# A change to a kernel

A Trainium2 kernel in raw Bass. Each change is traced through the code before it is run; then its result is given, and at the end why.

## The inputs

From the reference program:

~~~python
kernel_name = 'mk_audio_tower_d1_tok_audfeat2048_r4_e97e9c'
~~~

The reference program's inputs, by name, type and shape:

~~~text
x: float32 [128, 375, 512]
L0_attn_Wq: float32 [512, 512]
L0_attn_Wk: float32 [128, 512]
L0_attn_Wv: float32 [128, 512]
L0_attn_Wo: float32 [512, 512]
L0_ffn_gate_w: float32 [512, 8]
L0_ffn_w1: float32 [8, 512, 448]
L0_ffn_w2: float32 [8, 448, 512]
L0_ffn_w3: float32 [8, 512, 448]
L0_ffn_sw1: float32 [512, 448]
L0_ffn_sw2: float32 [448, 512]
L0_ffn_sw3: float32 [512, 448]
L0_ffn_expert_bias: float32 [8]
~~~

## The kernel

This version passes the check below. Parts that the changes do not touch are left out, as marked.

~~~python
from contextlib import ExitStack
import concourse.bass as bass
from concourse import mybir
F32 = mybir.dt.float32
F32R = mybir.dt.float32r
BF16 = mybir.dt.bfloat16
I32 = mybir.dt.int32
U32 = mybir.dt.uint32
ALU = mybir.AluOpType
ACT = mybir.ActivationFunctionType
AX = mybir.AxisListType
P = 128
PASSES = ((0, 0), (0, 1), (1, 0))
EPS = 1e-5
GROUP_TILES = 3
GROUP = GROUP_TILES * P
class Signal:
    def __init__(self, sem, per=1, batches=None):
        self.sem, self.per, self.batches = sem, per, batches
    def at(self, batch, k=None):
        j, off = batch
        if self.batches and isinstance(j, int) and 2 * j + off >= self.batches:
            j, off, k = 0, self.batches - 1, None
        value = 2 * self.per * j + (self.per * off + (self.per if k is None else k))
        return max(value, 0) if isinstance(value, int) else value
# ... lines 26 to 28 left out
    def of(self, batch):
        return self.sems[batch[1] % 2]
    def at(self, batch):
        value = 16 * self.per * batch[0] + 16 * self.per * (batch[1] // 2 + 1)
        return max(value, 0) if isinstance(value, int) else value
def back(batch, k):
    return (batch[0], batch[1] - k)
def audio_tower(nc, x, wq, wk, wv, wo, gate_w, w1, w2, w3, sw1, sw2, sw3, expert_bias, cos, sin, out):
    NB, C3, D = x.shape
    C = C3 // 3
    E, _, HID = w1.shape
    HD = 64
    NH = wq.shape[0] // HD
    NKV = wk.shape[0] // HD
    G = NH // NKV
    QKV = (NH + 2 * NKV) * HD
    QK = (NH + NKV) * HD
    KC = D // P
    HC = 4
# ... lines 48 to 51 left out
    ENTRY = 2
    NOWHERE = 1 << 22
    TILES = (2 * TOKENS - E) // P + E
    TRIPLES, PAIRS = (TILES - E) // 3, E
# ... lines 56 to 59 left out
    LAG = 3
    VW = HD + 1
    assert NB % 2 == 0 and D == 512 and HW * HC == HID and NH == 8 and NKV == 2
    REGIONS = -(-(E * CAP + GROUP) // P) * P
    routed = nc.dram_tensor("routed_entries", (REGIONS, ENTRY), F32).ap()
    normed = nc.dram_tensor("normed_rows", (TOKENS, D), F32).ap()
    with ExitStack() as ctx:
        def sem(name):
            return ctx.enter_context(nc.semaphore(name))
        def sbuf(name, shape, dt=F32, where=ctx):
            return where.enter_context(nc.sbuf_tensor(name, shape, dt))
# ... lines 71 to 74 left out
        ps = ctx.enter_context(nc.psum_tensor("ps", [P, 8, 512], F32))
        ident = sbuf("ident", [P, P])
        base = sbuf("base", [P, E])
        T = GROUP_TILES
        early = sbuf("early", [P, 2 * KC * HID])
        weights_raw = sbuf("weights_raw", [P, KC, D])
        entries = [sbuf(f"entries{p}", [P, T, ENTRY]) for p in range(2)]
        rows = [sbuf(f"rows{i}", [P, D]) for i in range(T)]
# ... lines 83 to 87 left out
        first_row = sbuf("first_row", [1, E])
        tiles_f = sbuf("tiles_f", [1, E])
        whole = sbuf("whole", [1, E])
        whole_i = sbuf("whole_i", [1, E], I32)
        spare = sbuf("spare", [1, 1])
        spare_i = sbuf("spare_i", [1, 1], I32)
        sums = [sbuf(f"sums{q}", [1, 2, 2 * E]) for q in range(2)]
        kinds = sbuf("kinds", [1, 2, E + 1])
        skip = sbuf("skip", [1, 2, E])
        THIRD = 16
        ONE_THIRD = float((1 << THIRD) // 3 + 1)
        assert TILES * ((1 << THIRD) // 3 + 1) < 1 << 24
        assert 2 * 3 * D + D == 2 * KC * HID
        raws = (early[:, 0:KC * HID].rearrange("p (k h) -> p k h", k=KC),
# ... lines 102 to 115 stand in the diff
        w2s = resident("w2s", [P, HC, D])
        TAIL = HID - 3 * P
        assert 2 * TAIL == P and HC == 4
        cos_t = sbuf("cos_t", [P, HD], F32, tower)
        sin_t = sbuf("sin_t", [P, HD], F32, tower)
        bias_t = sbuf("bias_t", [P, E], F32, tower)
        iota8 = sbuf("iota8", [P, E], F32, tower)
        tri = sbuf("tri", [P, P], BF16, tower)
        ones16 = sbuf("ones16", [P, P], BF16, tower)
        mhalf = sbuf("mhalf", [P, 1], F32, tower)
        tokf = sbuf("tokf", [P, 1], F32, tower)
        X = [early[:, p * 3 * D:(p + 1) * 3 * D].rearrange("p (a d) -> p a d", a=3) for p in range(2)]
        xn = early[:, 6 * D:7 * D]
# ... lines 129 to 135 stand in the diff
        x_scaled, qk_hi, qk_lo = signal("x_scaled"), signal("qk_hi"), signal("qk_lo")
        blanked = sem("blanked")
        QS = 1.0 / float(C) ** 0.25
        with ExitStack() as c0:
            EVEN = C // 16 * 16
            q_in, kv_in, o_in, w1_in, w3_in, w2_in, small_in, rest_in = (
                c0.enter_context(nc.semaphore(n)) for n in
                ("q_in", "kv_in", "o_in", "w1_in", "w3_in", "w2_in", "small_in", "rest_in"))
            s_const, s_const2, s_pe, s_hi, s_lo, s_set, s_empty = (
                c0.enter_context(nc.semaphore(n)) for n in
# ... lines 146 to 291 left out
        h2 = pair("h2", [P, D])
        y = pair("y", [P, D])
        yT = parts("yT", [P, KC, P])
        th = one("th", [P, HID])
        ga = one("ga", [P, HID])
        gb = one("gb", [P, HID])
        hT = parts("hT", [P, HC, P])
        h3 = pair("h3", [P, D])
        nl, ex, se, rse = one("nl", [P, 1]), one("ex", [P, E]), one("se", [P, 1]), one("rse", [P, 1])
        sc, met, v8, i8 = one("sc", [P, E]), one("met", [P, E]), one("v8", [P, E]), one("i8", [P, E], U32)
        i2 = one("i2", [P, 2])
        oh = one("oh", [P, 2, E])
        m16 = one("m16", [P, E], BF16)
        junk = one("junk", [P, E])
        posb = one("posb", [P, E])
        slotf = one("slotf", [P, 2])
        slot = pair("slot", [P, 2], I32)
        entry = [pair(f"entry{k}_", [P, ENTRY]) for k in range(2)]
        h3_out, y_out = (dma_signal(n) for n in ("h3_out", "y_out"))
        scattered = dma_signal("scattered", 2)
        wo_ps, xT_ps, vT_ps, eT_ps = signal("wo_ps"), signal("xT_ps"), signal("vT_ps"), signal("eT_ps", KC)
        q_ps, yT_ps, kv_ps = signal("q_ps"), signal("yT_ps"), signal("kv_ps")
        up_ps, qk_ps, rT_ps, hT_ps = signal("up_ps", 2), signal("qk_ps", KC), signal("rT_ps"), signal("hT_ps")
        s_ps, o_ps, pv_ps, aT_ps = signal("s_ps", 2), signal("o_ps"), signal("pv_ps", 2), signal("aT_ps")
        rank_ps, dn_ps = signal("rank_ps"), signal("dn_ps")
        xT_hi, vT_hi, yT_hi, v_sb, th_sb = (signal(n) for n in ("xT_hi", "vT_hi", "yT_hi", "v_sb", "th_sb"))
        ex_sb, e_sb, qkT_hi, hT_hi = signal("ex_sb"), signal("e_sb", KC), signal("qkT_hi"), signal("hT_hi")
# ... lines 319 to 324 left out
        rope_sb, nl_sb, ga_sb, gb_sb = signal("rope_sb", 3), signal("nl_sb"), signal("ga_sb"), signal("gb_sb")
        qkT_lo, hT_lo, pick, m16_sb = signal("qkT_lo"), signal("hT_lo"), signal("pick", 12), signal("m16_sb")
        rden_sb, attn_sb, rz_sb = signal("rden_sb", 2), signal("attn_sb", 2), signal("rz_sb")
        e_lo = signal("e_lo", KC)
        h3_sb, aT_lo, place = signal("h3_sb"), signal("aT_lo"), signal("place", 5)
# ... lines 330 to 332 left out
        def alone(eng):
            eng.sem_inc(past, 1)
# ... lines 335 to 352 left out
        RANKS = D - 2 * E
        CAPF = 50.0
        TANH = 1.0 / (16.0 * CAPF)
        with nc.Block() as block:
            @block.sync
            def _(sp):
# ... lines 359 to 361 left out
                def load(b):
# ... lines 363 to 366 left out
                    src = x[n] if isinstance(n, int) else x[bass.ds(n, 1)].rearrange("o c d -> (o c) d")
                    sp.dma_start(X[b[1] % 2][0:C, :, :],
                                 src.rearrange("(a c) d -> c a d", a=3)).then_inc(x_in.of(b), 16)
                def first_weights():
# ... lines 371 to 377 left out
                    for side in range(2):
                        sp.dma_start(raws[2][side * TAIL:(side + 1) * TAIL, 3, :],
                                     w2[0, 3 * P:HID, :]).then_inc(w_in[2].of((0, 0)), 16)
                def step(t, has, n):
                    f, g = back(t, 2), back(t, 3)
                    if n == NB:
                        first_weights()
                    if has(-1):
                        load(back(t, -1))
                    if has(2):
# ... lines 388 to 403 stand in the diff
            def _(pe):
                def turn(bank, src):
                    for k in range(KC):
                        last = nc.tensor.transpose(ps[:, bank, k * C:(k + 1) * C], src[0:C, k * P:(k + 1) * P],
                                                   ident[0:C, 0:C])
                    return last
                def step(t, has, n):
# ... lines 411 to 415 left out
                    def scores(i):
# ... lines 417 to 425 left out
                        for n_, (b, c) in enumerate(PASSES):
                            last = nc.tensor.matmul(ps[:, (i + 1) % 2, :], qk[b][0:C, 0, i * P:(i + 1) * P],
                                                    qk[c][0:C, 1, :], start=(n_ == 0), stop=(n_ == 2))
                        last.then_inc(qk_ps.sem, 1)
                    def turn_weights(j):
# ... lines 431 to 434 left out
                        for i in range(KC):
                            last = nc.tensor.transpose(ps[:, j % 2, i * P:(i + 1) * P], e[:, i, j * P:(j + 1) * P],
                                                       ident[:])
                        last.then_inc(eT_ps.sem, 1)
# ... lines 439 to 441 left out
                    def attend(kv):
                        pe.wait_ge(p_sb.sem, p_sb.at(f, kv + 1))
                        for j in range(G):
                            last = nc.tensor.matmul(ps[0:C, 7 - kv, j * VW:(j + 1) * VW],
# ... lines 446 to 451 stand in the diff
                    if has(3):
                        pe.wait_ge(tanh_sb.sem, tanh_sb.at(f))
                        product(pe, ps[0:C, 7, 0:HID], yT, w3s, P, 0, HID, yT_lo.sem, yT_lo.at(g)).then_inc(up_ps.sem, 1)
# ... lines 455 to 457 left out
                    if has(0):
                        pe.wait_ge(x_in.of(t), x_in.at(t))
                        pe.wait_ge(qkT_lo.sem, qkT_lo.at(f))
                        for k in range(KC):
                            last = nc.tensor.transpose(ps[:, 2, k * C:(k + 1) * C],
                                                       X[p][0:C, 2, k * P:(k + 1) * P], ident[0:C, 0:C])
                        last.then_inc(vT_ps.sem, 1)
                    if has(1):
                        pe.wait_ge(xn_sb.sem, xn_sb.at(a))
                        pe.wait_ge(place.sem, place.at(back(g, 1)))
                        turn(3, xn).then_inc(xT_ps.sem, 1)
                    if has(2):
                        pe.wait_ge(v_sb.sem, v_sb.at(f))
                        pe.wait_ge(gb_sb.sem, gb_sb.at(g))
                        attend(0)
                        pe.wait_ge(ga_sb.sem, ga_sb.at(g))
                        attend(1)
                    if has(1):
# ... lines 476 to 481 stand in the diff
                        for k in range(3):
                            nc.tensor.transpose(ps[:, 2, k * C:(k + 1) * C], gb[0:C, k * P:(k + 1) * P],
                                                ident[0:C, 0:C])
                        nc.tensor.transpose(ps[0:TAIL, 2, 3 * C:4 * C], gb[0:C, 3 * P:HID],
                                            ident[0:C, 0:C]).then_inc(hT_ps.sem, 1)
# ... lines 487 to 502 left out
                    if has(3):
                        pe.wait_ge(attn_sb.sem, attn_sb.at(f))
                        pe.wait_ge(hT_hi.sem, hT_hi.at(g))
                        for part in range(2):
                            for k in range(3):
                                down_part(k, part)
                        pe.wait_ge(hT_lo.sem, hT_lo.at(g))
                        for part in range(2):
                            down_part(3, part)
# ... lines 512 to 523 stand in the diff
                        pe.wait_ge(hT_lo.sem, hT_lo.at(g))
                        if has(0):
                            pe.wait_ge(vT_sb.sem, vT_sb.at(t))
                        for k in range(NH // 2 + 1):
                            last = nc.tensor.transpose(ps[:, 2 + k // 4, (k % 4) * C:(k % 4 + 1) * C],
                                                       rc[0:C, k * P:(k + 1) * P], ident[0:C, 0:C])
                        last.then_inc(rT_ps.sem, 1)
# ... lines 531 to 541 left out
                    if has(1):
# ... lines 543 to 546 left out
                        for kv in range(NKV):
                            r = slice(kv * HD, (kv + 1) * HD)
                            for i, (b, c) in enumerate(PASSES):
                                last = nc.tensor.matmul(ps[0:C, 5 + 2 * kv, 0:G * C], qkT[b][r, NH // 2, :],
# ... lines 551 to 564 left out
            def _(act):
# ... lines 566 to 576 left out
                def step(t, has, n):
# ... lines 578 to 614 left out
                    if has(0):
# ... lines 616 to 621 left out
                        for i in range(KC):
                            nc.scalar.activation(e[:, i, :], e[:, i, :], ACT.Copy,
                                                 scale=rz[:, i:i + 1]).then_inc(e_norm.sem, 1)
# ... lines 625 to 640 left out
                    if has(0):
# ... lines 642 to 645 left out
                        nc.scalar.activation(vT[0][:, :, :], vT_full[:, :, :], ACT.Copy).then_inc(vT_hi.sem, 1)
# ... lines 647 to 651 left out
                    if has(1):
                        act.wait_ge(rT_ps.sem, rT_ps.at(a))
                        act.wait_ge(s_ps.sem, s_ps.at(f))
                        nc.scalar.activation(qkT[0][:, 0:4, :], ps[:, 2, 0:4 * C].rearrange("p (k c) -> p k c", k=4),
# ... lines 656 to 661 stand in the diff
                    if has(1):
                        soften(0)
                    if has(0):
                        act.wait_ge(o_ps.sem, o_ps.at(t))
                        act.wait_ge(h2_sb.sem, h2_sb.at(f))
                        nc.scalar.activation(h[p][0:C, :], ps[0:C, 0, :], ACT.Copy).then_inc(h_sb.sem, 1)
# ... lines 668 to 682 stand in the diff
                            nc.vector.tensor_reduce(negmax[:, i:i + 1], ps[:, (i + 1) % 2, :], AX.X, ALU.max,
                                                    negate=True).then_inc(max_sb.sem, 1)
                    def weights_lo(j):
                        dve.wait_ge(e_hi.sem, e_hi.at(t, j + 1))
                        dve.wait_ge(o_ps.sem, o_ps.at(a))
                        nc.vector.tensor_tensor(e_cut[1][:, j, :], ps[:, j % 2, :], e_cut[0][:, j, :].bitcast(F32),
                                                ALU.subtract).then_inc(e_lo.sem, 1)
                    def normalise(kv):
# ... lines 691 to 693 left out
                        nc.vector.reciprocal(rd_v, av[:, :, HD]).then_inc(rden_sb.sem, 1)
                        dve.wait_ge(rden_sb.sem, rden_sb.at(f, kv + 1))
                        dve.wait_ge(aT_ps.sem, aT_ps.at(g))
                        nc.vector.tensor_tensor(attn[0:C, kv * G:(kv + 1) * G, :], av[:, :, 0:HD],
                                                rd_v[:, :, None].to_broadcast([C, G, HD]),
                                                ALU.mult).then_inc(attn_sb.sem, 1)
                    def chosen(ins):
                        ins.then_inc(pick.sem, 1)
                        c[0] += 1
                        dve.wait_ge(pick.sem, pick.at(g, c[0]))
# ... lines 704 to 709 stand in the diff
                        dve.wait_ge(st1_sb.sem, st1_sb.at(a))
                        alone(dve)
                        nc.vector.bn_aggr(ag1[0:C, :], st1[0:C, :]).then_inc(ag1_sb.sem, 1)
                    if has(3):
                        dve.wait_ge(th_sb.sem, th_sb.at(g))
# ... lines 715 to 719 left out
                    if has(1):
                        dve.wait_ge(rs1_sb.sem, rs1_sb.at(a))
# ... lines 722 to 745 stand in the diff
                    if has(0):
                        dve.wait_ge(e_sb.sem, e_sb.at(t))
                        dve.wait_ge(e_norm.sem, e_norm.at(a))
                        nc.vector.reciprocal(rz[:, :], total[:, :]).then_inc(rz_sb.sem, 1)
# ... lines 750 to 776 stand in the diff
                    if has(1):
                        dve.wait_ge(rT_ps.sem, rT_ps.at(f))
# ... lines 779 to 782 left out
                        nc.vector.tensor_tensor(rc[0:C, :].rearrange("p (h d) -> p h d", h=heads),
                                                flat.rearrange("p (h d) -> p h d", h=heads),
                                                cos_t[0:C, None, :].to_broadcast([C, heads, HD]),
                                                ALU.mult).then_inc(rope_sb.sem, 1)
# ... lines 787 to 805 left out
                    if has(2):
                        dve.wait_ge(rs2_sb.sem, rs2_sb.at(f))
                        dve.wait_ge(y_out.of(back(f, 2)), y_out.at(back(f, 2)))
                        nc.vector.tensor_scalar(y[pf][0:C, :], h2[pf][0:C, :], ag2[0:C, 0:1], rs2[0:C, :],
                                                ALU.subtract, ALU.mult).then_inc(y_sb.sem, 1)
                    if has(1):
                        dve.wait_ge(qkT_hi.sem, qkT_hi.at(a))
                        nc.vector.tensor_tensor(qkT[1][:, 0:4, :], ps[:, 2, 0:4 * C].rearrange("p (k c) -> p k c", k=4),
# ... lines 814 to 877 stand in the diff
                then(nc.vector.tensor_copy(sums[0][:, :, E:2 * E], kinds[:, :, 0:E]))
                upto = running(2)
                then(nc.vector.tensor_scalar(skip[:, 0, :], triples, -float(GROUP), float(CAP), ALU.mult, ALU.add))
                then(nc.vector.tensor_tensor(skip[:, 1, :], kinds[:, 0, 1:E + 1], triples, ALU.subtract))
                then(nc.vector.tensor_scalar(skip[:, 1, :], skip[:, 1, :], float(GROUP), float(CAP), ALU.mult, ALU.add))
# ... lines 883 to 903 left out
            def _(pool):
# ... lines 905 to 922 left out
                def step(t, has, n):
# ... lines 924 to 926 left out
                    if has(0):
# ... lines 928 to 930 left out
                        nc.gpsimd.tensor_tensor(out=vT[1][:, :, 0:C], in0=vT_full[:, :, :],
                                                in1=vT[0][:, :, 0:C].bitcast(F32),
                                                op=ALU.subtract).then_inc(vT_lo.sem, 1)
                    if has(1):
                        pool.wait_ge(rope_sb.sem, rope_sb.at(a))
                        pool.wait_ge(rT_ps.sem, rT_ps.at(f))
                        alone(pool)
                        nc.gpsimd.tensor_tensor(out=rc[0:C, :], in0=rc[0:C, :], in1=rsn[0:C, :],
# ... lines 939 to 944 stand in the diff
                            alone(pool)
                        cut_scores(back(t, -1))
                    if has(3):
                        if n == LAG:
                            pool.wait_ge(blanked, 16)
                        pool.wait_ge(pick.sem, pick.at(g))
                        pool.wait_ge(place.sem, place.at(g))
# ... lines 952 to 959 left out
                for i in range(T):
                    nc.gpsimd.indirect_dma_start(
                        rows[i][:], None, normed, bass.IndirectOffsetOnAxis(
                            ap=entries[0][:, i, 0:1].bitcast(I32), axis=0),
                        bounds_check=pool.to_reg(TOKENS - 1), oob_is_err=False).then_inc(rows_in[i], 16)
        tower.close()
        with ExitStack() as c2:
            def pair(name, shape, dt=F32):
                return [sbuf(f"{name}{p}", shape, dt, c2) for p in range(2)]
            FULL = 3
            BLOCKS = FULL + 1
            assert 2 * TAIL == P and T == 3
# ... lines 972 to 978 stand in the diff
            th, ga, vb = (sbuf(n, [P, GROUP], F32, c2) for n in ("eth", "ega", "evb"))
            gb = pair("egb", [P, GROUP])
            uT = [sbuf("uT_hi", [P, BLOCKS, GROUP], F32R, c2), sbuf("uT_lo", [P, FULL, GROUP], F32R, c2)]
            res = [sbuf(f"res{i}", [P, D], F32, c2) for i in range(T)]
            def tiles(name, per=1):
# ... lines 984 to 993 stand in the diff
                return 2 if isinstance(j, int) and off >= TRIPLES else T
            def tile_of(group, i):
# ... lines 996 to 1020 left out
            with nc.Block() as block:
                @block.sync
                def _(sp):
                    def at(table, group):
                        n = 2 * group[0] + group[1]
                        return table[0:1, n:n + 1] if isinstance(n, int) else table[0:1, bass.ds(n, 1)]
# ... lines 1027 to 1136 left out
                def _(act):
                    def split_up(group, n):
                        act.wait_ge(w_in[n].of(group), w_in[n].at(group))
                        act.wait_ge(u_ps.sem, u_ps.at(block_of(back(group, 2), FULL)))
                        nc.scalar.activation(W13[group[1] % 2][0][:, :, n * HID:(n + 1) * HID], raws[n][:],
                                             ACT.Copy).then_inc(w_hi[n].sem, 1)
# ... lines 1143 to 1146 left out
                    def scale_rows(group, i):
                        act.wait_ge(rows_in[i], landed(group))
                        nc.scalar.activation(rows[i][:], rows[i][:], ACT.Copy,
                                             scale=entries[group[1] % 2][:, i, 1:2]).then_inc(scaled.sem, 1)
# ... lines 1151 to 1154 left out
                    def tanh(group, c, n=P):
# ... lines 1156 to 1159 left out
                        nc.scalar.activation(th[0:n, 0:m], ps[0:n, 2 + 2 * (c % 2), 0:m], ACT.Tanh,
                                             scale=0.5).then_inc(th_sb.sem, 1)
# ... lines 1162 to 1165 left out
                    def small_end(group, after, left):
                        tanh(group, 3, TAIL)
                        act.wait_ge(gb_sb.sem, gb_sb.at(back(block_of(group, FULL), BLOCKS)))
                        nc.scalar.activation(vb[0:TAIL, 0:P * size(group)], ps[TAIL:P, 4, 0:P * size(group)], ACT.Copy).then_inc(vb_sb.sem, 1)
# ... lines 1170 to 1172 left out
                        if left:
                            rows_hi(after, 1)
                            split_down(after)
                            if size(after) > 2:
                                rows_hi(after, 2)
# ... lines 1178 to 1187 stand in the diff
                        if size(group) == 2:
                            tanh(group, 0)
                            if left:
                                split_up(after, 0)
# ... lines 1192 to 1220 left out
                def _(dve):
# ... lines 1222 to 1229 left out
                    def split_up(group, n):
                        part = slice(n * HID, (n + 1) * HID)
                        w = W13[group[1] % 2]
                        dve.wait_ge(w_hi[n].sem, w_hi[n].at(group))
                        nc.vector.tensor_tensor(w[1][:, :, part], raws[n][:], w[0][:, :, part].bitcast(F32),
                                                ALU.subtract).then_inc(w_lo[n].sem, 1)
# ... lines 1236 to 1267 left out
                    def inner_lo(group, c):
# ... lines 1269 to 1274 left out
                        else:
                            nc.vector.tensor_tensor(uT[0][TAIL:P, c, 0:m], gb[c % 2][0:TAIL, 0:m],
                                                    uT[0][0:TAIL, c, 0:m].bitcast(F32),
                                                    ALU.subtract).then_inc(uT_lo.sem, 1)
# ... lines 1279 to 1281 left out
                        dve.wait_ge(added.sem, added.at(earlier(group, i)))
                        nc.vector.tensor_copy(res[i][:], ps[:, RES_BANK[i], :]).then_inc(res_sb.sem, 1)
                    def work(group, first, left):
# ... lines 1285 to 1292 stand in the diff
                            split_down(group)
                        for c in range(FULL):
                            gate(group, c)
                            if left and c < 2 and size(group) == 2:
# ... lines 1297 to 1385 left out
~~~

## The check

Each version is built for the chip and then run in the instruction-level simulator with its race detector on. The run must end, and the outputs must be finite and agree with the reference within bounds. A version can fail by a data race, a semaphore race, a deadlock, NaN or inf, wrong values, a read of memory that it has not written, or a refusal by the build. The simulator fills memory that was never written with NaN and refuses most reads of bytes that still belong to an earlier tile.

## Change 1, to the kernel above

~~~diff
--- before.py
+++ after.py
@@ -102,14 +102,22 @@
                 early[:, KC * HID:2 * KC * HID].rearrange("p (k h) -> p k h", k=KC), weights_raw[:, :, :])
         def pair_of(name, per=1):
             return DmaSignal(*(sem(f"{name}_{p}") for p in range(2)), per)
+        mixed = sbuf("mixed", [P, 2 * KC * 2 * HID], F32R)
+        assert 2 * KC * QKV + 2 * KC * P == 2 * KC * 2 * HID
+        first_up = [mixed[:, q * KC * 2 * HID:(q + 1) * KC * 2 * HID].rearrange("p (k h) -> p k h", k=KC) for q in range(2)]
         entries_in = pair_of("entries_in")
         rows_in = [sem(f"rows_in_{i}") for i in range(T)]
         w_in = [pair_of("w_in0"), pair_of("w_in1", 2), pair_of("w_in2", 3)]
         tables = sem("tables")
+        scaled = Signal(sem("t_scaled"))
+        w_hi, w_lo = ([Signal(sem(f"{part}{n}")) for n in range(3)] for part in ("w_hi", "w_lo"))
         tower = ctx.enter_context(ExitStack())
         def resident(name, shape):
             return (sbuf(name + "_hi", shape, F32R, tower), sbuf(name + "_lo", shape, F32R, tower))
-        wqkv = resident("wqkv", [P, KC, QKV])
+        wqkv = [mixed[:, q * KC * QKV:(q + 1) * KC * QKV].rearrange("p (k h) -> p k h", k=KC) for q in range(2)]
+        TAIL_OF_WQKV = 2 * KC * QKV
+        vT = [mixed[:, TAIL_OF_WQKV + q * KC * P:TAIL_OF_WQKV + q * KC * P + KC * C].rearrange("p (k c) -> p k c", k=KC)
+              for q in range(2)]
         woT = resident("woT", [P, KC, D])
         w1g = resident("w1g", [P, KC, HG])
         w3s = resident("w3s", [P, KC, HID])
@@ -129,7 +137,6 @@
         qk_high = [sbuf(f"qk_high{p}", [P, 2, D], F32R, tower) for p in range(2)]
         qk_low = sbuf("qk_low", [P, 2, D], F32R, tower)
         vaug = sbuf("vaug", [P, NKV, VW], F32, tower)
-        vT = [sbuf(f"vT_{part}", [P, KC, C], F32R, tower) for part in ("high", "low")]
         BLANK = next(n for n in range(120, 0, -1) if REGIONS // P % n == 0)
         blank = sbuf("blank", [P, BLANK, ENTRY], F32, tower)
         x_in = dma_signal("x_in")
@@ -388,16 +395,17 @@
                         sp.wait_ge(y_sb.sem, y_sb.at(f))
                         alone(sp)
                         sp.dma_start(rows_of(normed, f), y[f[1] % 2][0:C, :]).then_inc(y_out.of(f), 16)
+                    if n == NB + LAG - 1:
+                        for b in ((0, NB - 2), (0, NB - 1)):
+                            sp.wait_ge(y_out.of(b), y_out.at(b))
+                            sp.wait_ge(scattered.of(b), scattered.at(b))
+                        sp.dma_start(entries[0][:], routed[0:GROUP, :].rearrange(
+                            "(p i) c -> p i c", p=P)).then_inc(entries_in.of((0, 0)), 16)
                     if has(3):
                         sp.wait_ge(h3_sb.sem, h3_sb.at(g))
                         alone(sp)
                         sp.dma_start(rows_of(out, g), h3[g[1] % 2][0:C, :]).then_inc(h3_out.of(g), 16)
                 each_step(sp, step)
-                for b in ((0, NB - 2), (0, NB - 1)):
-                    sp.wait_ge(y_out.of(b), y_out.at(b))
-                    sp.wait_ge(scattered.of(b), scattered.at(b))
-                sp.dma_start(entries[0][:], routed[0:GROUP, :].rearrange(
-                    "(p i) c -> p i c", p=P)).then_inc(entries_in.of((0, 0)), 16)
                 for b in ((0, NB - 2), (0, NB - 1)):
                     sp.wait_ge(h3_out.of(b), h3_out.at(b))
             @block.tensor
@@ -446,6 +454,14 @@
                                                     prob[0:C, kv, j * C:(j + 1) * C], vaug[0:C, kv, :],
                                                     start=True, stop=True)
                         last.then_inc(pv_ps.sem, 1)
+                    def rank():
+                        pe.wait_ge(m16_sb.sem, m16_sb.at(g))
+                        pe.wait_ge(aT_lo.sem, aT_lo.at(f))
+                        nc.tensor.matmul(ps[0:C, 3, RANKS:RANKS + E], tri[0:C, 0:C], m16[0:C, :],
+                                         start=True, stop=True)
+                        nc.tensor.matmul(ps[:, 3, RANKS + E:RANKS + 2 * E], ones16[0:C, :], m16[0:C, :],
+                                         start=True, stop=True).then_inc(rank_ps.sem, 1)
+                    end = n == NB + LAG - 1
                     if has(0):
                         scores(0)
                         scores(1)
@@ -476,6 +492,8 @@
                         pe.wait_ge(yT_lo.sem, yT_lo.at(g))
                         pe.wait_ge(xT_hi.sem, xT_hi.at(a))
                         product(pe, ps[0:C, 4, :], xT, wqkv, P, 0, D, xT_lo.sem, xT_lo.at(a)).then_inc(q_ps.sem, 1)
+                    if end:
+                        rank()
                     if has(3):
                         pe.wait_ge(gb_sb.sem, gb_sb.at(g))
                         pe.wait_ge(vT_sb.sem, vT_sb.at(t))
@@ -512,12 +530,8 @@
                         for k in range(3):
                             last = down_part(k, 0, c=1, last=(k == 2))
                         last.then_inc(dn_ps.sem, 1)
-                        pe.wait_ge(m16_sb.sem, m16_sb.at(g))
-                        pe.wait_ge(aT_lo.sem, aT_lo.at(f))
-                        nc.tensor.matmul(ps[0:C, 3, RANKS:RANKS + E], tri[0:C, 0:C], m16[0:C, :],
-                                         start=True, stop=True)
-                        nc.tensor.matmul(ps[:, 3, RANKS + E:RANKS + 2 * E], ones16[0:C, :], m16[0:C, :],
-                                         start=True, stop=True).then_inc(rank_ps.sem, 1)
+                        if not end:
+                            rank()
                     if has(1):
                         pe.wait_ge(rope_add.sem, rope_add.at(a))
                         pe.wait_ge(aT_lo.sem, aT_lo.at(f))
@@ -656,6 +670,12 @@
                                              ACT.Copy)
                         nc.scalar.activation(qkT[0][:, 4, :], ps[:, 3, 0:C], ACT.Copy).then_inc(qkT_hi.sem, 1)
                     if has(2):
+                        if n == NB + LAG - 2:
+                            act.wait_ge(kv_ps.sem, kv_ps.at((0, NB - 1)))
+                            for u in range(2):
+                                act.wait_ge(w_in[u].of((0, 0)), w_in[u].at((0, 0)))
+                                nc.scalar.activation(first_up[0][:, :, u * HID:(u + 1) * HID], raws[u],
+                                                     ACT.Copy).then_inc(w_hi[u].sem, 1)
                         act.wait_ge(yT_ps.sem, yT_ps.at(f))
                         act.wait_ge(up_ps.sem, up_ps.at(g))
                         hi_part(yT, 4).then_inc(yT_hi.sem, 1)
@@ -668,15 +688,54 @@
                     if has(1):
                         soften(1)
                 each_step(act, step)
+                for i in range(T):
+                    act.wait_ge(rows_in[i], 16)
+                    nc.scalar.activation(rows[i][:], rows[i][:], ACT.Copy,
+                                         scale=entries[0][:, i, 1:2]).then_inc(scaled.sem, 1)
             @block.vector
             def _(dve):
                 def lo_part(dst, bank):
                     return nc.vector.tensor_tensor(dst[1][:, :, 0:C], ps[:, bank, 0:KC * C].rearrange(
                         "p (k c) -> p k c", k=KC), dst[0][:, :, 0:C].bitcast(F32), ALU.subtract)
+                done = [0]
+                def then(ins):
+                    ins.then_inc(tables, 1)
+                    done[0] += 1
+                    dve.wait_ge(tables, done[0])
+                def whole_part(dst_i, dst, src, factor, shift):
+                    if factor is not None:
+                        then(nc.vector.tensor_scalar(dst, src, factor, None, ALU.mult))
+                        src = dst
+                    then(nc.vector.tensor_copy(dst_i, src))
+                    then(nc.vector.tensor_scalar(dst_i, dst_i, shift, None, ALU.logical_shift_right))
+                    then(nc.vector.tensor_copy(dst, dst_i))
+                def running(rows_):
+                    for q, by in enumerate((1, 2, 4)):
+                        src, dst = sums[q % 2], sums[1 - q % 2]
+                        then(nc.vector.tensor_tensor(dst[:, 0:rows_, E:2 * E], src[:, 0:rows_, E:2 * E],
+                                                     src[:, 0:rows_, E - by:2 * E - by], ALU.add))
+                    return sums[1]
+                triples, pairs = kinds[:, 0, 0:E], kinds[:, 1, 0:E]
+                def count_tiles():
+                    then(nc.vector.tensor_tensor(tiles_f[:], base[0:1, :], first_row[:], ALU.subtract))
+                    then(nc.vector.tensor_scalar(tiles_f[:], tiles_f[:], float(P - 1), None, ALU.add))
+                    whole_part(whole_i[:], tiles_f[:], tiles_f[:], None, P.bit_length() - 1)
+                    whole_part(whole_i[:], triples, tiles_f[:], ONE_THIRD, THIRD)
+                def count_groups():
+                    then(nc.vector.scalar_tensor_tensor(tiles_f[:], triples, -3.0, tiles_f[:], ALU.mult, ALU.add))
+                    then(nc.vector.tensor_scalar(pairs, tiles_f[:], 0.5, None, ALU.is_gt))
+                    then(nc.vector.tensor_reduce(spare[:], pairs, AX.X, ALU.add))
+                    then(nc.vector.tensor_scalar(spare[:], spare[:], -1.0, float(PAIRS), ALU.mult, ALU.add))
+                    whole_part(spare_i[:], spare[:], spare[:], ONE_THIRD, THIRD)
+                    whole_part(whole_i[:], whole[:], triples, None, 1)
+                    then(nc.vector.tensor_copy(sums[0][:, 0, E:2 * E], whole[:]))
+                    upto = running(1)
+                    then(nc.vector.tensor_scalar(upto[:, 0, E:2 * E], upto[:, 0, E:2 * E], spare[:, 0:1], None, ALU.min))
                 def step(t, has, n):
                     a, f, g = back(t, 1), back(t, 2), back(t, 3)
                     pa, pf, pg = a[1] % 2, f[1] % 2, g[1] % 2
                     c = [0]
+                    end = n == NB + LAG - 1
                     def maxima(k):
                         for i in (2 * k, 2 * k + 1):
                             dve.wait_ge(qk_ps.sem, qk_ps.at(t, i + 1))
@@ -704,6 +763,62 @@
                     def placed(ins, k):
                         ins.then_inc(place.sem, 1)
                         dve.wait_ge(place.sem, place.at(g, k))
+                    def gated():
+                        dve.wait_ge(ex_sb.sem, ex_sb.at(g))
+                        nc.vector.scalar_tensor_tensor(ga[0:C, :], th[0:C, :], 1.0, ps[0:C, 6, 0:HID],
+                                                       ALU.add, ALU.mult).then_inc(ga_sb.sem, 1)
+                        dve.wait_ge(ga_sb.sem, ga_sb.at(g))
+                        dve.wait_ge(up_ps.sem, up_ps.at(g))
+                        dve.wait_ge(hT_ps.sem, hT_ps.at(back(g, 1)))
+                        nc.vector.scalar_tensor_tensor(gb[0:C, :], ga[0:C, :], 0.5, ps[0:C, 7, 0:HID],
+                                                       ALU.mult, ALU.mult).then_inc(gb_sb.sem, 1)
+                    def scored():
+                        dve.wait_ge(place.sem, place.at(back(g, 1)))
+                        chosen(nc.vector.reciprocal(rse[0:C, :], se[0:C, :]))
+                        chosen(nc.vector.tensor_scalar(sc[0:C, :], ex[0:C, :], rse[0:C, :], None, ALU.mult))
+                        chosen(nc.vector.tensor_tensor(met[0:C, :], sc[0:C, :], bias_t[0:C, :], ALU.add))
+                        alone(dve)
+                        chosen(nc.vector.max(v8[0:C, :], met[0:C, :]))
+                    def picked():
+                        alone(dve)
+                        chosen(nc.vector.max_index(i8[0:C, :], v8[0:C, :], met[0:C, :]))
+                        chosen(nc.vector.tensor_copy(i2[0:C, :], i8[0:C, 0:2]))
+                        for k in range(2):
+                            chosen(nc.vector.tensor_scalar(oh[0:C, k, :], iota8[0:C, :], i2[0:C, k:k + 1], None,
+                                                           ALU.is_equal))
+                        dve.wait_ge(rank_ps.sem, rank_ps.at(back(g, 1)))
+                        nc.vector.tensor_tensor(m16[0:C, :], oh[0:C, 0, :], oh[0:C, 1, :],
+                                                ALU.add).then_inc(m16_sb.sem, 1)
+                    def inner():
+                        dve.wait_ge(hT_hi.sem, hT_hi.at(g))
+                        nc.vector.tensor_tensor(hT[1][:, 0:3, 0:C],
+                                                ps[:, 2, 0:3 * C].rearrange("p (k c) -> p k c", k=3),
+                                                hT[0][:, 0:3, 0:C].bitcast(F32), ALU.subtract)
+                        nc.vector.tensor_tensor(hT[0][TAIL:P, 3, 0:C], ps[0:TAIL, 2, 3 * C:4 * C],
+                                                hT[0][0:TAIL, 3, 0:C].bitcast(F32),
+                                                ALU.subtract).then_inc(hT_lo.sem, 1)
+                    def summed():
+                        dve.wait_ge(dn_ps.sem, dn_ps.at(g))
+                        dve.wait_ge(h3_out.of(back(g, 2)), h3_out.at(back(g, 2)))
+                        nc.vector.tensor_tensor(h3[pg][0:C, :], ps[0:C, 6, :], h2[pg][0:C, :],
+                                                ALU.add).then_inc(h3_sb.sem, 1)
+                    def entered():
+                        dve.wait_ge(scattered.of(back(g, 2)), scattered.at(back(g, 2)))
+                        for k in range(2):
+                            chosen(nc.vector.scalar_tensor_tensor(junk[0:C, :], sc[0:C, :], 1.0, oh[0:C, k, :],
+                                                                  ALU.mult, ALU.mult, accum_out=entry[k][pg][0:C, 1:2]))
+                        chosen(nc.vector.tensor_scalar(tokf[:], tokf[:], float(C), None, ALU.add))
+                        for k in range(2):
+                            last = nc.vector.tensor_copy(entry[k][pg][0:C, 0:1].bitcast(I32), tokf[0:C, :])
+                        chosen(last)
+                    def ranked():
+                        dve.wait_ge(rank_ps.sem, rank_ps.at(g))
+                        placed(nc.vector.tensor_tensor(posb[0:C, :], ps[0:C, 3, RANKS:RANKS + E], base[0:C, :], ALU.add), 1)
+                        placed(nc.vector.tensor_tensor(base[:, :], ps[:, 3, RANKS + E:RANKS + 2 * E], base[:, :], ALU.add), 2)
+                        for k in range(2):
+                            placed(nc.vector.scalar_tensor_tensor(junk[0:C, :], posb[0:C, :], 1.0, oh[0:C, k, :],
+                                                                  ALU.mult, ALU.mult, accum_out=slotf[0:C, k:k + 1]), 3 + k)
+                        placed(nc.vector.tensor_copy(slot[pg][0:C, :], slotf[0:C, :]), 5)
                     if has(1):
                         dve.wait_ge(h_sb.sem, h_sb.at(a))
                         nc.vector.bn_stats(st1[0:C, :], h[pa][0:C, :]).then_inc(st1_sb.sem, 1)
@@ -722,24 +837,12 @@
                         dve.wait_ge(xT_ps.sem, xT_ps.at(f))
                         nc.vector.tensor_scalar(xn[0:C, :], h[pa][0:C, :], ag1[0:C, 0:1], rs1[0:C, :],
                                                 ALU.subtract, ALU.mult).then_inc(xn_sb.sem, 1)
-                    if has(3):
-                        dve.wait_ge(ex_sb.sem, ex_sb.at(g))
-                        nc.vector.scalar_tensor_tensor(ga[0:C, :], th[0:C, :], 1.0, ps[0:C, 6, 0:HID],
-                                                       ALU.add, ALU.mult).then_inc(ga_sb.sem, 1)
-                        dve.wait_ge(ga_sb.sem, ga_sb.at(g))
-                        dve.wait_ge(up_ps.sem, up_ps.at(g))
-                        dve.wait_ge(hT_ps.sem, hT_ps.at(back(g, 1)))
-                        nc.vector.scalar_tensor_tensor(gb[0:C, :], ga[0:C, :], 0.5, ps[0:C, 7, 0:HID],
-                                                       ALU.mult, ALU.mult).then_inc(gb_sb.sem, 1)
+                    if has(3) and not end:
+                        gated()
                     if has(0):
                         maxima(1)
-                    if has(3):
-                        dve.wait_ge(place.sem, place.at(back(g, 1)))
-                        chosen(nc.vector.reciprocal(rse[0:C, :], se[0:C, :]))
-                        chosen(nc.vector.tensor_scalar(sc[0:C, :], ex[0:C, :], rse[0:C, :], None, ALU.mult))
-                        chosen(nc.vector.tensor_tensor(met[0:C, :], sc[0:C, :], bias_t[0:C, :], ALU.add))
-                        alone(dve)
-                        chosen(nc.vector.max(v8[0:C, :], met[0:C, :]))
+                    if has(3) and not end:
+                        scored()
                     if has(1):
                         dve.wait_ge(xT_hi.sem, xT_hi.at(a))
                         lo_part(xT, 3).then_inc(xT_lo.sem, 1)
@@ -750,27 +853,13 @@
                     if has(2):
                         normalise(0)
                         normalise(1)
-                    if has(3):
-                        alone(dve)
-                        chosen(nc.vector.max_index(i8[0:C, :], v8[0:C, :], met[0:C, :]))
-                        chosen(nc.vector.tensor_copy(i2[0:C, :], i8[0:C, 0:2]))
-                        for k in range(2):
-                            chosen(nc.vector.tensor_scalar(oh[0:C, k, :], iota8[0:C, :], i2[0:C, k:k + 1], None,
-                                                           ALU.is_equal))
-                        dve.wait_ge(rank_ps.sem, rank_ps.at(back(g, 1)))
-                        nc.vector.tensor_tensor(m16[0:C, :], oh[0:C, 0, :], oh[0:C, 1, :],
-                                                ALU.add).then_inc(m16_sb.sem, 1)
+                    if has(3) and not end:
+                        picked()
                     if has(2):
                         dve.wait_ge(aT_hi.sem, aT_hi.at(f))
                         lo_part(aT, 3).then_inc(aT_lo.sem, 1)
-                    if has(3):
-                        dve.wait_ge(hT_hi.sem, hT_hi.at(g))
-                        nc.vector.tensor_tensor(hT[1][:, 0:3, 0:C],
-                                                ps[:, 2, 0:3 * C].rearrange("p (k c) -> p k c", k=3),
-                                                hT[0][:, 0:3, 0:C].bitcast(F32), ALU.subtract)
-                        nc.vector.tensor_tensor(hT[0][TAIL:P, 3, 0:C], ps[0:TAIL, 2, 3 * C:4 * C],
-                                                hT[0][0:TAIL, 3, 0:C].bitcast(F32),
-                                                ALU.subtract).then_inc(hT_lo.sem, 1)
+                    if has(3) and not end:
+                        inner()
                     if has(0):
                         weights_lo(0)
                         weights_lo(1)
@@ -814,64 +903,32 @@
                                                 qkT[0][:, 0:4, :].bitcast(F32), ALU.subtract)
                         nc.vector.tensor_tensor(qkT[1][:, 4, :], ps[:, 3, 0:C], qkT[0][:, 4, :].bitcast(F32),
                                                 ALU.subtract).then_inc(qkT_lo.sem, 1)
-                    if has(3):
-                        dve.wait_ge(dn_ps.sem, dn_ps.at(g))
-                        dve.wait_ge(h3_out.of(back(g, 2)), h3_out.at(back(g, 2)))
-                        nc.vector.tensor_tensor(h3[pg][0:C, :], ps[0:C, 6, :], h2[pg][0:C, :],
-                                                ALU.add).then_inc(h3_sb.sem, 1)
-                    if has(3):
-                        dve.wait_ge(scattered.of(back(g, 2)), scattered.at(back(g, 2)))
-                        for k in range(2):
-                            chosen(nc.vector.scalar_tensor_tensor(junk[0:C, :], sc[0:C, :], 1.0, oh[0:C, k, :],
-                                                                  ALU.mult, ALU.mult, accum_out=entry[k][pg][0:C, 1:2]))
-                        chosen(nc.vector.tensor_scalar(tokf[:], tokf[:], float(C), None, ALU.add))
-                        for k in range(2):
-                            last = nc.vector.tensor_copy(entry[k][pg][0:C, 0:1].bitcast(I32), tokf[0:C, :])
-                        chosen(last)
+                    if has(3) and not end:
+                        summed()
+                    if has(3) and not end:
+                        entered()
                     if has(2):
                         dve.wait_ge(yT_hi.sem, yT_hi.at(f))
                         lo_part(yT, 4).then_inc(yT_lo.sem, 1)
-                    if has(3):
-                        dve.wait_ge(rank_ps.sem, rank_ps.at(g))
-                        placed(nc.vector.tensor_tensor(posb[0:C, :], ps[0:C, 3, RANKS:RANKS + E], base[0:C, :], ALU.add), 1)
-                        placed(nc.vector.tensor_tensor(base[:, :], ps[:, 3, RANKS + E:RANKS + 2 * E], base[:, :], ALU.add), 2)
-                        for k in range(2):
-                            placed(nc.vector.scalar_tensor_tensor(junk[0:C, :], posb[0:C, :], 1.0, oh[0:C, k, :],
-                                                                  ALU.mult, ALU.mult, accum_out=slotf[0:C, k:k + 1]), 3 + k)
-                        placed(nc.vector.tensor_copy(slot[pg][0:C, :], slotf[0:C, :]), 5)
+                        if n == NB + LAG - 2:
+                            dve.wait_ge(w_hi[1].sem, 1)
+                            nc.vector.tensor_tensor(first_up[1][:, :, HID:2 * HID], raws[1],
+                                                    first_up[0][:, :, HID:2 * HID].bitcast(F32),
+                                                    ALU.subtract).then_inc(w_lo[1].sem, 1)
+                    if has(3) and not end:
+                        ranked()
+                    if end:
+                        scored()
+                        picked()
+                        entered()
+                        ranked()
+                        gated()
+                        count_tiles()
+                        inner()
+                        count_groups()
+                        summed()
                 each_step(dve, step)
-                done = [0]
-                def then(ins):
-                    ins.then_inc(tables, 1)
-                    done[0] += 1
-                    dve.wait_ge(tables, done[0])
-                def whole_part(dst_i, dst, src, factor, shift):
-                    if factor is not None:
-                        then(nc.vector.tensor_scalar(dst, src, factor, None, ALU.mult))
-                        src = dst
-                    then(nc.vector.tensor_copy(dst_i, src))
-                    then(nc.vector.tensor_scalar(dst_i, dst_i, shift, None, ALU.logical_shift_right))
-                    then(nc.vector.tensor_copy(dst, dst_i))
-                def running(rows_):
-                    for q, by in enumerate((1, 2, 4)):
-                        src, dst = sums[q % 2], sums[1 - q % 2]
-                        then(nc.vector.tensor_tensor(dst[:, 0:rows_, E:2 * E], src[:, 0:rows_, E:2 * E],
-                                                     src[:, 0:rows_, E - by:2 * E - by], ALU.add))
-                    return sums[1]
-                triples, pairs = kinds[:, 0, 0:E], kinds[:, 1, 0:E]
-                then(nc.vector.tensor_tensor(tiles_f[:], base[0:1, :], first_row[:], ALU.subtract))
-                then(nc.vector.tensor_scalar(tiles_f[:], tiles_f[:], float(P - 1), None, ALU.add))
-                whole_part(whole_i[:], tiles_f[:], tiles_f[:], None, P.bit_length() - 1)
-                whole_part(whole_i[:], triples, tiles_f[:], ONE_THIRD, THIRD)
-                then(nc.vector.scalar_tensor_tensor(tiles_f[:], triples, -3.0, tiles_f[:], ALU.mult, ALU.add))
-                then(nc.vector.tensor_scalar(pairs, tiles_f[:], 0.5, None, ALU.is_gt))
-                then(nc.vector.tensor_reduce(spare[:], pairs, AX.X, ALU.add))
-                then(nc.vector.tensor_scalar(spare[:], spare[:], -1.0, float(PAIRS), ALU.mult, ALU.add))
-                whole_part(spare_i[:], spare[:], spare[:], ONE_THIRD, THIRD)
-                whole_part(whole_i[:], whole[:], triples, None, 1)
-                then(nc.vector.tensor_copy(sums[0][:, 0, E:2 * E], whole[:]))
-                upto = running(1)
-                then(nc.vector.tensor_scalar(upto[:, 0, E:2 * E], upto[:, 0, E:2 * E], spare[:, 0:1], None, ALU.min))
+                upto = sums[1]
                 then(nc.vector.tensor_tensor(whole[:], upto[:, 0, E:2 * E], upto[:, 0, E - 1:2 * E - 1], ALU.subtract))
                 then(nc.vector.scalar_tensor_tensor(triples, whole[:], -2.0, triples, ALU.mult, ALU.add))
                 then(nc.vector.scalar_tensor_tensor(pairs, whole[:], 3.0, pairs, ALU.mult, ALU.add))
@@ -939,6 +996,12 @@
                                                 op=ALU.add).then_inc(rope_add.sem, 1)
                     if has(2):
                         rstd(f, ag2, ve2, rs2, ag2_sb, ve2_sb, rs2_sb, y_sb)
+                        if n == NB + LAG - 2:
+                            pool.wait_ge(w_hi[0].sem, 1)
+                            alone(pool)
+                            nc.gpsimd.tensor_tensor(out=first_up[1][:, :, 0:HID], in0=raws[0],
+                                                    in1=first_up[0][:, :, 0:HID].bitcast(F32),
+                                                    op=ALU.subtract).then_inc(w_lo[0].sem, 1)
                     if has(-1):
                         if has(2):
                             pool.wait_ge(y_sb.sem, y_sb.at(f))
@@ -972,7 +1035,7 @@
             TURN_BANK = (0, 1, 5)
             RES_BANK = (6, 7, 4)
             HALF = HID + TAIL
-            W13 = [[sbuf(f"up_{part}{p}", [P, KC, 2 * HID], F32R, c2) for part in ("hi", "lo")] for p in range(2)]
+            W13 = [first_up, [sbuf(f"up_{part}", [P, KC, 2 * HID], F32R, c2) for part in ("hi", "lo")]]
             W2 = [[sbuf(f"down_{part}{p}", [P, BLOCKS, D], F32R, c2) for part in ("hi", "lo")] for p in range(2)]
             goal = pair("goal", [P, T], I32)
             rT = [sbuf(f"rT_{part}", [P, KC, GROUP], F32R, c2) for part in ("hi", "lo")]
@@ -984,10 +1047,9 @@
                 return Signal(c2.enter_context(nc.semaphore(name)), per)
             added = tiles("added", 16)
             rT_ps, u_ps, d_ps = tiles("t_rT_ps"), tiles("t_u_ps", 2), tiles("t_d_ps")
-            scaled, rT_hi, th_sb, vb_sb, uT_hi = (tiles("t_" + n) for n in ("scaled", "rT_hi", "th_sb", "vb_sb", "uT_hi"))
+            rT_hi, th_sb, vb_sb, uT_hi = (tiles("t_" + n) for n in ("rT_hi", "th_sb", "vb_sb", "uT_hi"))
             goal_sb = tiles("goal_sb")
             rT_lo, ga_sb, gb_sb, uT_lo, res_sb = (tiles("t_" + n) for n in ("rT_lo", "ga_sb", "gb_sb", "uT_lo", "res_sb"))
-            w_hi, w_lo = [tiles(f"w_hi{n}") for n in range(3)], [tiles(f"w_lo{n}") for n in range(3)]
             cleared = c2.enter_context(nc.semaphore("cleared"))
             def size(group):
                 j, off = group
@@ -1178,10 +1240,6 @@
                     def work(group, first, left):
                         after = back(group, -1)
                         if first:
-                            split_up(group, 0)
-                            split_up(group, 1)
-                            for i in range(size(group)):
-                                scale_rows(group, i)
                             for i in range(size(group)):
                                 rows_hi(group, i)
                             split_down(group)
@@ -1285,8 +1343,6 @@
                         after = back(group, -1)
                         if first:
                             goals(group)
-                            split_up(group, 0)
-                            split_up(group, 1)
                             for i in range(size(group)):
                                 rows_lo(group, i)
                         if size(back(group, 1)) > 2:
~~~

### Trace

1. The diff, hunk by hunk.
 - Allocations: `mixed` takes in `wqkv` and `vT`, and `first_up` views the same bytes. `scaled`, `w_hi` and `w_lo` move to the outer scope. The old `vT` goes.
 - SP: the `entries[0]` load moves into step NB+LAG-1, ahead of the last `h3` store.
 - PE: `rank()` is factored out, and with `end` it runs earlier.
 - ACT: at n = NB+LAG-2 it writes `first_up[0]`. After the loop it scales `rows[i]`.
 - DVE: the table helpers move up. The routing blocks become `gated`, `scored`, `picked`, `inner`, `summed`, `entered` and `ranked`, with another order at `end`. It also writes one half of `first_up[1]`.
 - Pool: it writes the other half of `first_up[1]`.
 - Second part: `W13[0]` is `first_up`, and the first group's `split_up` and `scale_rows` calls go.

2. Sizes. D = 512 gives KC = 4, and QKV = 12·64 = 768. TAIL = 64 gives HID = 448. The assert reads 2·4·768 + 2·4·128 = 6144 + 1024 = 7168, and 2·4·896 = 7168. `first_up[0]` is columns 0..3583 and `first_up[1]` is 3584..7167. `wqkv` occupies 0..6143 and the two `vT` views start at 6144 and 6656. With C at most 128 each view ends inside its 512 columns. `mixed` takes 28672 bytes against 24576 + 32·C before, a growth of 4096 − 32·C bytes. The second part loses an equal 28672 bytes. The printed lines give no total, and the growth is small.

3. Are the `wqkv` bytes still read when ACT overwrites them? ACT does `act.wait_ge(kv_ps.sem, kv_ps.at((0, NB - 1)))`, whose value is (NB-1) + 1 = NB. At n = NB+1, `has(1)` is false (a = NB), so the last projections belong to n = NB. The Trainium skill says that matmuls complete in program order, so a `kv_ps` of NB covers every earlier PE read. The kv product lines are left out; the name and the `NKV` use fit k and v together. The `q_ps` product stands earlier in the step. Nothing printed contradicts the wait.

4. Are `vT` bytes overwritten early by DVE or Pool? DVE waits `w_hi[1]` at 1 and Pool waits `w_hi[0]` at 1. Both increments come from ACT instructions behind the `kv_ps` wait. Pool's write of `vT[1]` and its read of `vT[0]` are signalled by `vT_lo`, which the product needs. That chain carries over.

5. Signal counts. The first group's increments of `w_hi[0]`, `w_hi[1]`, `w_lo[0]`, `w_lo[1]` and T of `scaled` occur once in the tower, and the same calls are removed from `work` for `first`. The `w_in` waits are 16 for u = 0 and 32 for u = 1 (per 2), as `split_up` used. `first_weights()` is issued at n = NB, before ACT reaches n = NB+1, and does not depend on ACT's later work in any printed line. Operands: Pool's operands are all SBUF and start at partition 0, and so are DVE's.

6. The SP move. At n = NB+2 SP waits for `scattered` of NB-1, which Pool issues in that same step after `pick` and `place`. Could that stall on the `h3` store now behind it? `scattered` needs `entered` and `ranked`. `ranked` needs `rank_ps`, and PE's `rank()` needs `m16_sb` from `picked`. None needs `h3_out` of the last batch. `summed` waits `h3_out.of(back(g, 2))`, an older store. No cycle shows.

7. PE at `end`. `rank()` comes before the hT transposes, which wait `gb_sb`. DVE's end order is `scored`, `picked`, `entered`, `ranked`, `gated`, so `rank_ps` is delivered before `gb` is made. The up products precede `rank()` and feed `gated`. Both sides run in a matching order.

8. DVE at `end`, taken by its waits. At n = NB+2 only `has(3)` holds, with g = NB-1. The first printed block waits `dve.wait_ge(th_sb.sem, th_sb.at(g))`, followed by five left-out lines. `gated`, `scored`, `picked`, `inner`, `summed`, `entered` and `ranked` are all skipped by `and not end`, and the `has(0)`, `has(1)` and `has(2)` blocks are off. The next routing instruction is therefore `scored()`.

9. What does `scored` read? Its lines are `chosen(nc.vector.reciprocal(rse[0:C, :], se[0:C, :]))` and `sc = ex * rse`. Its only opening wait is `place.sem` for batch g-1, a DVE signal of the previous step. The inner waits are on `pick`, again DVE's own. Who writes `ex` and `se`? The names are the exponentials and their sum, announced by `ex_sb`. The needed maximum `nl` has signal `nl_sb` and comes from logits in PSUM, so the exponential follows DVE's own `nl` instruction. The exponential belongs to ScalarE: the Trainium skill keeps transcendentals off VectorE.

10. Where is `ex_sb` waited for? The printed wait is `dve.wait_ge(ex_sb.sem, ex_sb.at(g))`, the first line of `gated`. In the old order, kept for n ≤ NB+1, `gated` runs before `scored`, so the wait covers both. For a middle trip, g = k: `gated` waits `ex_sb` at k+1, then `scored` reads `se`. At `end`, with g = NB-1, `scored` reads first, while `ex_sb` may still be NB-1, and the wait for NB comes four functions later.

11. Does another line close it? `th_sb` announces the tanh, which ACT issues for `th`; it says nothing about an exponential that still has to wait for `nl`. `up_ps` and `rank_ps` come from PE, and `m16` depends on `picked`, later. The left-out five lines could hold another `ex_sb` wait only if the one in `gated` were redundant. On the printed lines nothing orders ACT's write of `ex` and `se` with DVE's read. The engines run independently, and the Trainium skill says that they synchronise only through semaphores.

12. Consequence. The read of `se` races with ACT's write for the last batch. DVE gets there almost directly after issuing `nl`, so the values of batch NB-2 may also be picked up. That would mis-route tokens, but the unordered access itself comes first for the race detector.

13. Remaining places. `count_tiles` follows `ranked`, where `base` is complete through `placed`. `inner` follows `count_tiles`, and its `hT_hi` needs `gb` from `gated`, already done. `upto = sums[1]` matches what `running(1)` returns. No second fault appears there.

14. Weighing. The aliasing of `mixed` is guarded by `kv_ps` and `w_hi`, and the SP and PE reorderings show no cycle. The last step's `scored()` ahead of `gated()` loses the only printed wait on `ex_sb`, and this holds on every schedule because it is a missing order. The forecast is a data race on `se` and `ex`; the left-out lines leave a small doubt.

Verdict before the run: it fails with a data race (chance of passing: 13 in 100).

### Result

The version failed with a data race.

~~~text
RaceCondition: Single-core race (core 0)
WRITE(se) without proper synchronization with prior op READ(se) which is DVE instruction #6789, but this WRITE is only synchronized with DVE instructions through #6788.
Prior Instruction I-4780 : DVE Reciprocal wait:S[place]>=635 out=[dt.float32@rse_set:[[1, 125], [1, 1]]] in=[dt.float32@se_set:[[1, 125], [1, 1]]]  update:S[pick]++1
Current Instruction I-3455 : ACT Activation wait:S[pick]>=1524 out=[dt.float32@ex_set:[[8, 125], [1, 8]], dt.float32@se_set:[[1, 125], [1, 1]]] in=[dt.float32@ps_set+3520:[[4096, 125], [1, 8]], dt.float32@nl_set:[[1, 125], [1, 1]], 1, 0] func=ActivationFunctionType.Exp  update:S[ex_sb]++1
~~~

## Trying a fix

Step 10 found it: at `end`, `scored()` precedes the `ex_sb` wait. I-4780 is that Reciprocal, DVE #6789; `place` 635 = 5·127 and `pick` 1524 = 12·127 mark the last batch. I-3455, the Exp, is ordered only through #6788. The wait must stand before `scored()`.

~~~diff
--- before.py
+++ after.py
@@ -919,4 +919,5 @@
                         ranked()
                     if end:
+                        dve.wait_ge(ex_sb.sem, ex_sb.at(g))
                         scored()
                         picked()
~~~

The wait for batch NB-1 puts the Exp before both reads, of `se` and of `ex`. No count changes. The Exp cannot need `gated`, whose old order already waited for `ex_sb` before making `ga` and `gb`, and PE's `rank()` stands behind the up products, so a new cycle is unlikely. `pick` keeps 4 + 4 + 4 = 12 increments. What remains is a second fault, hidden so far, in the aliased `mixed` or in left-out lines. Chance of passing: 82 in 100.

The patched version passed the check.

The pass confirms that the `ex_sb` wait at `end` closes the race and that no second fault shows in the simulator; the patched version was not run on a chip. The patch cures the fault: it orders `Exp` before the reads of `ex` and `se`. It gives up only the freedom of the last batch's `scored()` to start before `Exp` has finished, and all of the change's reordering stays. No other printed place needs mending.

## Why change 1 failed

The deciding rule is that of step 11, that engines synchronise only through semaphores; the missing wait comes from the code. Before the change the `ex_sb` wait stood in the block that became `gated()`, ahead of the routing block, and DVE's in-order waits covered its reads too. A chip would be harmed as well: `scored()` can take `se` and `ex` of batch NB-2 and route the last batch's tokens wrongly (not run).

The trace in hindsight. The forecast was right, by the real cause. Steps 9 and 10 decided it, and both hold.

The recounted figures hold: the `mixed` sizes, `w_in` waits of 16 and 32, `kv_ps` and `ex_sb` at NB.

Step 9 inferred the writer of `se` from names; the message confirms an ACT `Exp` that reads `nl`. Step 11 left a doubt about the five omitted lines, and the race settles that they hold no closing wait. Step 3 rested partly on the omitted kv product lines; the patched version, which keeps that aliasing, supports it in the simulator only.

To carry over. When blocks on one engine's queue are reordered, list what each block reads that another engine writes, and what it overwrites that another engine reads or writes, and find a wait that orders each such access and stands ahead of it in the new order. Here a later block had inherited its `ex_sb` wait from an earlier one.
